# A change to a kernel

A Trainium2 kernel in Tile. Each change is traced through the code before it is run; then its result is given, and at the end why.

## The inputs

From the reference program:

~~~python
kernel_name = 'mk_conv_attn_hybrid_d4_conv_nchw96_3f3673'
~~~

The reference program's inputs, by name, type and shape:

~~~text
x: float32 [4, 96, 64, 64]
L0_conv_Win: float32 [192, 96]
L0_conv_conv_w: float32 [192, 1, 3, 3]
L0_conv_conv_b: float32 [192]
L0_conv_sel_w: float32 [4, 38, 192]
L0_conv_dt_w: float32 [4, 192, 6]
L0_conv_dt_b: float32 [4, 192]
L0_conv_A_logs: float32 [768, 16]
L0_conv_Ds: float32 [768]
L0_conv_ln_g: float32 [192]
L0_conv_ln_b: float32 [192]
L0_conv_Wout: float32 [96, 192]
L1_conv_w1: float32 [576, 96]
L1_conv_g1: float32 [576]
L1_conv_b1: float32 [576]
L1_conv_m1: float32 [576]
L1_conv_v1: float32 [576]
L1_conv_wd: float32 [576, 1, 3, 3]
L1_conv_gd: float32 [576]
L1_conv_bd: float32 [576]
L1_conv_md: float32 [576]
L1_conv_vd: float32 [576]
L1_conv_w2: float32 [96, 576]
L1_conv_g2: float32 [96]
L1_conv_b2: float32 [96]
L1_conv_m2: float32 [96]
L1_conv_v2: float32 [96]
L2_attn_w1: float32 [192, 96]
L2_attn_bn1_gamma: float32 [192]
L2_attn_bn1_beta: float32 [192]
L2_attn_bn1_mean: float32 [192]
L2_attn_bn1_var: float32 [192]
L2_attn_r: float32 [192, 192]
L2_attn_i: float32 [192, 192]
L2_attn_rb: float32 [192]
L2_attn_ib: float32 [192]
L2_attn_w2: float32 [96, 192]
L2_attn_bn2_gamma: float32 [96]
L2_attn_bn2_beta: float32 [96]
L2_attn_bn2_mean: float32 [96]
L2_attn_bn2_var: float32 [96]
L2_ffn_W1: float32 [384, 96]
L2_ffn_b1: float32 [384]
L2_ffn_W2: float32 [96, 384]
L2_ffn_b2: float32 [96]
L3_attn_Wqkv: float32 [96, 288]
L3_attn_bqkv: float32 [288]
L3_attn_Wff: float32 [96, 96]
L3_attn_bff: float32 [96]
L3_ffn_W1: float32 [384, 96]
L3_ffn_b1: float32 [384]
L3_ffn_W2: float32 [96, 384]
L3_ffn_b2: float32 [96]
~~~

## The kernel

This version passes the check below. Parts that the changes do not touch are left out, as marked.

~~~python
from contextlib import ExitStack
import numpy as np
import concourse.bass as bass
import concourse.tile as tile
from concourse import mybir
from concourse._compat import with_exitstack
F32 = mybir.dt.float32
F16 = mybir.dt.float16
F8 = mybir.dt.float8e5
AF = mybir.ActivationFunctionType
ALU = mybir.AluOpType
AX = mybir.AxisListType
PSUM = bass.MemoryType.PSUM
B, C, H, W = 4, 96, 64, 64
L = H * W
K, NS, R, DI = 4, 16, 6, 192
NE = R + 2 * NS
HID, NT1 = 576, 5
FF = 4 * C
CH = 512
NCH = L // CH
RPC = CH // W
NTOK = L // 128
NI, NJ = DI // 32, NS // 4
NE1 = NE + 1
POOL_C = (2, 5, 9, 12, 16, 19, 23)
ROWS1 = [128, 128, 128, 128, 64]
PE_CONV = (0, 1)
COLS = [
    ("convb_a", 1), ("convb_b", 1), ("ds_a", 4), ("ds_b", 4),
    ("lng_a", 1), ("lng_b", 1), ("lnb_a", 1), ("lnb_b", 1), ("alog", 96),
    ("g1", 5), ("b1", 5), ("m1", 5), ("v1", 5), ("gd", 5), ("bd", 5), ("md", 5), ("vd", 5),
    ("wd", 45), ("g2", 1), ("b2", 1), ("m2", 1), ("v2", 1),
    ("bn2_g", 1), ("bn2_b", 1), ("bn2_m", 1), ("bn2_v", 1),
    ("f2_b1", 3), ("f2_b2", 1), ("f3_b1", 3), ("f3_b2", 1), ("bff", 1),
]
ROWS = [
    ("convw", 9 * DI), ("g2", C), ("v2", C),
# ... lines 39 to 46 stand in the diff
        out[name] = slice(at, at + n)
        at += n
    return out, at
COL, NCOL = _offsets(COLS)
ROW, NROW = _offsets(ROWS)
CA, NCA = _offsets(CST_A)
CB, NCB = _offsets(CST_B)
@with_exitstack
def hybrid_kernel(ctx: ExitStack, tc: tile.TileContext, a: dict):
    nc = tc.nc
    mm = nc.tensor.matmul
    act = nc.scalar.activation
    x_mid = tc.dram_tile([B, C, L], F32, name="x_mid")
    small = ctx.enter_context(tc.tile_pool(name="small", bufs=1))
    cols = small.tile([128, NCOL], F32, name="cols")
    nc.sync.dma_start(cols, a["cols"])
    def col(name, i=0, rows=slice(0, 128)):
        at = COL[name].start + i
        return cols[rows, at : at + 1]
    def load_row(pool, name, parts, out=None):
        t = pool.tile([parts, ROW[name].stop - ROW[name].start], F32, name=f"row_{name}") if out is None else out
        nc.sync.dma_start(t, a["rows"][:, ROW[name]].partition_broadcast(parts))
        return t
    def rsqrt(out, var, eps):
# ... lines 71 to 76 stand in the diff
        rsqrt(s, v, eps)
        nc.vector.tensor_mul(s, s, g)
        nc.vector.tensor_mul(t, m, s)
        nc.vector.tensor_sub(t, b, t)
        return s, t
    with tc.tile_pool(name="ca", bufs=1) as ca, tc.tile_pool(name="xa", bufs=1) as xa, tc.tile_pool(
        name="psa", bufs=2, space=PSUM
    ) as psa, tc.tile_pool(name="dr", bufs=3, space=bass.MemoryType.DRAM) as dr:
        def bank(tag, bufs=None):
            return psa.tile([128, CH], F32, name=f"ps_{tag}", tag=tag, bufs=bufs)
# ... lines 87 to 111 stand in the diff
        ds_a = ca.tile([128, 1], F32, name="ds_a")
        ds_b = ca.tile([64, 1], F32, name="ds_b")
        nc.vector.reduce_sum(ds_a, cols[:, COL["ds_a"]], axis=AX.X)
        nc.vector.reduce_sum(ds_b, cols[:64, COL["ds_b"]], axis=AX.X)
        wo_a = ca.tile([128, C], F32, name="wo_a")
# ... lines 117 to 126 stand in the diff
        nc.vector.tensor_copy(wout_bias, p[:C, 0:1])
        nc.vector.tensor_scalar(wo_a, wo_a, col("lng_a"), None, ALU.mult)
        nc.vector.tensor_scalar(wo_b, wo_b, col("lng_b", rows=slice(0, 64)), None, ALU.mult)
# ... lines 130 to 137 stand in the diff
        with tc.tile_pool(name="prep_a", bufs=1) as pp:
            g2r, v2r = load_row(pp, "g2", 128), load_row(pp, "v2", 128)
            rsqrt(v2r, v2r, 1e-5)
            nc.vector.tensor_mul(v2r, v2r, g2r)
            nc.vector.tensor_mul(w2, w2, v2r.unsqueeze(1).to_broadcast([128, NT1, C]))
        def group_norm(xt, xp, wk):
            st = wk.tile([C, NCH, nc.vector.BN_STATS_DIM], F32, name="gn_st")
            for c in range(NCH):
                nc.vector.bn_stats(st[:, c, :], xt[:, c * CH : (c + 1) * CH])
            mv = wk.tile([C, 2], F32, name="gn_mv")
            nc.vector.bn_aggr(mv, st.rearrange("p c s -> p (c s)"))
            grp = cst[:C, CA["grp"]]
            gm = wk.tile([C, 4], F32, name="gn_g")
            p = bank("mm")
            mm(p[:C, 0:1], lhsT=grp, rhs=mv[:, 0:1], start=True, stop=True)
            nc.vector.tensor_copy(gm[:, 0:1], p[:C, 0:1])
            nc.vector.tensor_sub(gm[:, 1:2], mv[:, 0:1], gm[:, 0:1])
            nc.vector.scalar_tensor_tensor(gm[:, 1:2], gm[:, 1:2], gm[:, 1:2], mv[:, 1:2], ALU.mult, ALU.add)
            p = bank("mm")
# ... lines 157 to 165 stand in the diff
            nc.gpsimd.memset(t[:, 0, :], 0.0)
            nc.gpsimd.memset(t[:, H + 1, :], 0.0)
            nc.gpsimd.memset(t[:, 1 : H + 1, 0:1], 0.0)
            nc.gpsimd.memset(t[:, 1 : H + 1, W + 1 : W + 2], 0.0)
# ... lines 170 to 194 stand in the diff
                        scan_chunks(ua, ub, ya, yb, wk)
                    scan_output(xt, ya, yb, wk)
        def split(t):
            return t.rearrange("p (a b) -> p a b", a=RPC)
        def view(t, k, c):
            if k % 2 == 0:
                return split(t[:, c * CH : (c + 1) * CH])
            return t.rearrange("p (h w) -> p w h", h=H)[:, c * RPC : (c + 1) * RPC, :]
        def scan_chunks(ua, ub, ya, yb, wk):
            steps = [(k, n, NCH - 1 - n if k >= 2 else n) for k in range(K) for n in range(NCH)]
            def prepare(at):
                k, _, c = steps[at]
                p = bank("mm")
                mm(p[:NE], lhsT=sel_a[:, k, :], rhs=view(ua, k, c), start=True, stop=False)
                mm(p[:NE], lhsT=sel_b[:, k, :], rhs=view(ub, k, c), start=False, stop=True)
                xd = xds[at % 2]
                nc.scalar.copy(xd[:NE], p[:NE])
                bc = dr.tile([2 * NS, CH], F32, name="dram_bc")
                nc.sync.dma_start(bc, xd[: 2 * NS])
                delta = dr.tile([DI, CH], F32, name="dram_delta")
                du = dr.tile([DI, CH], F32, name="dram_du")
# ... lines 216 to 222 stand in the diff
                    act(z, z, AF.Ln, bias=1.0)
# ... lines 224 to 230 stand in the diff
            def load_states(s, j):
                for name, at in (("B", 4 * j), ("C", NS + 4 * j)):
                    t = wk.tile([128, CH], F32, name=f"rep_{name}", bufs=5)
                    nc.sync.dma_start(t, s["bc"][at : at + 4].unsqueeze(0).to_broadcast([32, 4, CH]))
                    s[name][j] = t
            def load_channels(s, i):
                for name, of in (("d", "delta"), ("g", "du")):
                    t = wk.tile([128, CH], F32, name=f"rep_{name}", bufs=9)
                    src = s[of][32 * i : 32 * i + 32].unsqueeze(1).to_broadcast([32, 4, CH])
                    nc.sync.dma_start(t, src)
                    s[name][i] = t
            def first_loads(s):
                load_states(s, 0)
# ... lines 244 to 252 left out
            for at, (k, n, c) in enumerate(steps):
                nxt = None
                if at + 1 < len(steps):
                    nxt = prepare(at + 1)
                    first_loads(nxt)
                order = slice(None, None, -1) if k >= 2 else slice(None)
                end = 0 if k >= 2 else CH - 1
                after = wk.tile([128, NI * NJ], F32, name="state") if n < NCH - 1 else None
                y01, y2 = bank("y01", 1), bank("y2", 1)
                for j in range(NJ):
                    for i in range(NI):
# ... lines 264 to 266 left out
                        da = bank("da")
                        act(da, cur["d"][i], AF.Exp, scale=aneg[:, av : av + 1])
                        db = wk.tile([128, CH], F32, name="db", bufs=3)
                        nc.gpsimd.tensor_mul(db, cur["g"][i], cur["B"][j])
                        h = wk.tile([128, CH], F32, name="hs") if pool_c else bank("h")
                        nc.vector.tensor_tensor_scan(
                            h[:, order], da[:, order], db[:, order],
                            0.0 if n == 0 else before[:, t : t + 1], ALU.mult, ALU.add,
                        )
                        if after is not None:
                            nc.scalar.copy(after[:, t : t + 1], h[:, end : end + 1])
                        hc = wk.tile([128, CH], F32, name="hc", bufs=3)
                        (nc.gpsimd if pool_c else nc.vector).tensor_mul(hc, h, cur["C"][j])
                        y = y01 if i < 4 else y2
                        q = 32 * (i % 4)
                        mm(y[q : q + 32], lhsT=cst[:, CA["stack"]], rhs=hc, start=j == 0, stop=j == NJ - 1)
                        if nxt is not None and j == NJ - 1 and i < NI // 2:
                            load_channels(nxt, NI // 2 + i)
                    if nxt is not None and j < NJ - 1:
# ... lines 286 to 295 stand in the diff
                for out, lo, hi in ((pa, 0, 128), (pb[:64], 128, DI)):
# ... lines 297 to 328 stand in the diff
                for t in PE_CONV:
                    diag[t] = hp.tile([128, 9, 128], F32, name=f"diag{t}")
                    wd = cols[:, COL["wd"].start + 9 * t : COL["wd"].start + 9 * t + 9]
                    nc.vector.tensor_mul(
                        diag[t], ident.unsqueeze(1).to_broadcast([128, 9, 128]),
                        wd.unsqueeze(2).to_broadcast([128, 9, 128]),
                    )
                h1 = []
                for t, rows in enumerate(ROWS1):
                    h = hp.tile([rows, H + 2, W + 2], F32, name=f"h1_{t}")
                    border(h)
                    h1.append(h)
                for c in range(NCH):
                    for t, rows in enumerate(ROWS1):
                        p = bank("da")
                        mm(p[:rows], lhsT=w1[:, t * 128 : t * 128 + rows], rhs=xt[:, c * CH : (c + 1) * CH],
                           start=True, stop=True)
                        act(h1[t][:, 1 + c * RPC : 1 + (c + 1) * RPC, 1 : W + 1],
                            p[:rows].rearrange("p (a b) -> p a b", a=RPC), AF.Relu,
                            bias=t1[:rows, t : t + 1], scale=s1[:rows, t : t + 1])
                for c in range(NCH):
                    h2 = []
                    for t, rows in enumerate(ROWS1):
                        def tap(i):
                            dy, dx = divmod(i, 3)
                            return h1[t][:, c * RPC + dy : c * RPC + dy + RPC, dx : dx + W]
                        if t in PE_CONV:
                            src = bank("h")
                            for i in range(9):
                                mm(src, lhsT=diag[t][:, i, :], rhs=tap(i), start=i == 0, stop=i == 8)
                        else:
                            src = wk.tile([rows, CH], F32, name="acc")
                            acc = src.rearrange("p (a b) -> p a b", a=RPC)
                            nc.vector.tensor_scalar(acc, tap(0), col("wd", 9 * t, slice(0, rows)), None, ALU.mult)
                            for i in range(1, 9):
                                nc.vector.scalar_tensor_tensor(
                                    acc, tap(i), col("wd", 9 * t + i, slice(0, rows)), acc, ALU.mult, ALU.add
                                )
                        h = wk.tile([rows, CH], F32, name=f"h2_{t}", bufs=2)
                        act(h, src[:rows], AF.Relu, bias=td[:rows, t : t + 1], scale=sd[:rows, t : t + 1])
                        h2.append(h)
                    po = bank("mm")
                    for t, rows in enumerate(ROWS1):
# ... lines 372 to 400 stand in the diff
        with tc.tile_pool(name="prep", bufs=1) as pp:
            w1t = pp.tile([C, DI], F32, name="w1t")
            nc.sync.dma_start(w1t, a["wa1_t"])
# ... lines 404 to 425 stand in the diff
                nc.sync.dma_start(w2f, a[f"{n}_w2_t"])
                nc.vector.tensor_copy(wq1, w1f, saturate=False)
                nc.vector.tensor_copy(wq2, w2f, saturate=False)
                at = COL[f"{n}_b1"].start
# ... lines 430 to 466 stand in the diff
            (nc.vector.tensor_copy if turn[0] else nc.scalar.copy)(out, src)
        def spectral(xt):
            layer_norm(xt, xn)
            for hh in range(2):
                hs = slice(hh * C, (hh + 1) * C)
                d = big.tile([128, C, 64], F32, name="d", tag="big")
                tok = xn.rearrange("p (a b) -> p b a", b=64)
                for g in range(16):
                    p = bank()
                    for e in range(4):
                        for s in (0, 64):
                            mm(p[s : s + 64, e * C : (e + 1) * C], lhsT=tok[:, g * 4 + e, :], rhs=wa1[:, hs],
                               start=True, stop=True)
                    nc.vector.scalar_tensor_tensor(
                        d[:, :, g * 4 : g * 4 + 4].rearrange("p h n -> p n h"),
# ... lines 482 to 487 stand in the diff
                    for e in range(8):
                        for s in (0, 64):
                            mm(p[s : s + 64, e * 64 : (e + 1) * 64], lhsT=d[:, g * 8 + e, :], rhs=r1[:, s : s + 64],
                               start=True, stop=True)
                    evacuate(z[:, :, g * 8 : g * 8 + 8].rearrange("p k h -> p h k"),
                             p.rearrange("p (h k) -> p h k", h=8))
                f = big.tile([128, C, 64], F32, name="f", tag="big")
                for g in range(16):
# ... lines 496 to 503 stand in the diff
                for g in range(C // 8):
                    p = bank()
                    for e in range(8):
                        for s in (0, 64):
                            mm(p[s : s + 64, e * 64 : (e + 1) * 64], lhsT=f[:, g * 8 + e, :], rhs=r2[:, s : s + 64],
# ... lines 509 to 521 stand in the diff
                    cs = slice(c * CH, (c + 1) * CH)
# ... lines 523 to 533 stand in the diff
                kv = wk.tile([128, 2 * C], F32, name="kv", bufs=3)
                evacuate(kv, p[:, : 2 * C])
                mm(pg[:C, :C], lhsT=kv[:, C : 2 * C], rhs=kv[:, :C], start=t == 0, stop=t == NTOK - 1)
            vk = wk.tile([C, C], F32, name="vk")
            nc.vector.tensor_mul(vk, pg[:C, :C], cst[:C, CB["mask"]])
            p = bank()
            mm(p[:C, :C], lhsT=vk, rhs=wff, start=True, stop=True)
            m1 = wk.tile([C, C], F32, name="m1")
# ... lines 542 to 559 stand in the diff
                hq = wk.tile([128, 3, CH], F8, name="hq")
                for m in range(3):
                    p = bank()
                    mm(p, lhsT=wq1[:, m * 128 : (m + 1) * 128], rhs=xq[:, cs], start=True, stop=True)
                    acc = wk.tile([128, CH], F16, name="acc16", bufs=3)
                    nc.scalar.copy(acc, p)
                    nc.vector.tensor_scalar(acc, acc, bq[:, m : m + 1], 0.0, ALU.add, ALU.max)
                    nc.gpsimd.tensor_copy(hq[:, m, :], acc, saturate=False)
                p = bank()
                for m in range(3):
                    mm(p[:C], lhsT=wq2[:, m, :], rhs=hq[:, m, :], start=m == 0, stop=m == 2)
# ... lines 571 to 582 stand in the diff
            feed_forward(xt, ffn[1], a["out"][b])
def _constants():
    f = np.float32
    i64 = np.arange(64)
    def pack(fields, width, values):
        out = np.zeros((128, width), f)
        for name, v in values.items():
            s = fields[name]
            out[: v.shape[0], s] = v
        return out
    cen = np.eye(DI) - 1.0 / DI
    cst_a = pack(CA, NCA, {
# ... lines 595 to 612 stand in the diff
    etab = np.concatenate([np.concatenate([c, -s], 2), np.concatenate([s, c], 2)], 0)
    gtab = np.concatenate([c, -s], 0)
    return {"cst_a": cst_a, "cst_b": cst_b, "etab": etab.astype(f), "gtab": gtab.astype(f)}
def _layout(v):
    def column(x):
        x = np.asarray(x)
        x = x.reshape(x.shape[0], -1)
        return np.pad(x, ((0, 128 - x.shape[0]), (0, 0)))
    def tiles(x, n):
# ... lines 622 to 627 stand in the diff
    l3 = {k[8:]: np.asarray(x) for k, x in v.items() if k.startswith("L3_attn_")}
    ff = {"f2": {k[7:]: np.asarray(x) for k, x in v.items() if k.startswith("L2_ffn_")},
          "f3": {k[7:]: np.asarray(x) for k, x in v.items() if k.startswith("L3_ffn_")}}
    ds = l0["Ds"].reshape(K, DI).T
    cols = {
        "convb_a": l0["conv_b"][:128], "convb_b": l0["conv_b"][128:],
        "ds_a": ds[:128], "ds_b": ds[128:],
        "lng_a": l0["ln_g"][:128], "lng_b": l0["ln_g"][128:],
        "lnb_a": l0["ln_b"][:128], "lnb_b": l0["ln_b"][128:],
        "alog": l0["A_logs"].reshape(K, NI, 32, NJ, 4).transpose(2, 4, 0, 1, 3).reshape(128, 96),
        "wd": tiles(l1["wd"].reshape(HID, 9), NT1),
        "bn2_g": l2["bn2_gamma"], "bn2_b": l2["bn2_beta"], "bn2_m": l2["bn2_mean"], "bn2_v": l2["bn2_var"],
        "bff": l3["bff"],
    }
    for n in ("g1", "b1", "m1", "v1", "gd", "bd", "md", "vd"):
        cols[n] = tiles(l1[n], NT1)
    for n in ("g2", "b2", "m2", "v2"):
        cols[n] = l1[n]
    for n, w in ff.items():
        cols[f"{n}_b1"] = tiles(w["b1"], 3)
        cols[f"{n}_b2"] = w["b2"]
    rows = {
        "convw": l0["conv_w"].reshape(DI, 9).T, "g2": l1["g2"], "v2": l1["v2"],
        "bn1_g": l2["bn1_gamma"], "bn1_b": l2["bn1_beta"], "bn1_m": l2["bn1_mean"], "bn1_v": l2["bn1_var"],
        "bn2_g": l2["bn2_gamma"], "bn2_v": l2["bn2_var"],
        "rd": np.diagonal(l2["r"]), "id": np.diagonal(l2["i"]),
# ... lines 654 to 677 stand in the diff
def kernel(**inputs):
    import concourse.bacc as bacc
    from concourse.bass_utils import run_bass_kernel_spmd
    arrays = _layout(inputs)
    nc = bacc.Bacc("TRN2", target_bir_lowering=False, num_devices=1)
    a = {
        n: nc.dram_tensor(f"in_{n}", x.shape, mybir.dt.from_np(x.dtype), kind="ExternalInput").ap()
        for n, x in arrays.items()
    }
    a["out"] = nc.dram_tensor("out", (B, C, L), F32, kind="ExternalOutput").ap()
    with tile.TileContext(nc) as tc:
        hybrid_kernel(tc, a)
    r = run_bass_kernel_spmd(nc, [{f"in_{n}": x for n, x in arrays.items()}], core_ids=[0])
    return r.results[0]["out"].reshape(B, C, H, W)
~~~

## The check

Each version is built for the chip and then run in the instruction-level simulator with its race detector on. The run must end, and the outputs must be finite and agree with the reference within bounds. A version can fail by a data race, a semaphore race, a deadlock, NaN or inf, wrong values, a read of memory that it has not written, or a refusal by the build. The simulator fills memory that was never written with NaN and refuses most reads of bytes that still belong to an earlier tile. Tile gives a tile its slot at its first write; tiles of one tag take their slots in the order in which the code first writes them, while other ready work may be reordered; a deadlock over slots is found when the kernel is built.

## Change 1, to the kernel above

~~~diff
--- before.py
+++ after.py
@@ -39,8 +39,8 @@
     ("bn1_g", DI), ("bn1_b", DI), ("bn1_m", DI), ("bn1_v", DI), ("bn2_g", C), ("bn2_v", C),
     ("rd", DI), ("id", DI),
 ]
-CST_A = [("ident", 128), ("cen_a", DI), ("cen_b", DI), ("stack", 32), ("grp", C), ("ones", 1)]
-CST_B = [("ident", 128), ("cen", C), ("ones", 1), ("r1", 128), ("r2", 128), ("mask", C), ("ri", 128)]
+CST_A = [("ident", 128), ("cen_a", DI), ("cen_b", DI), ("stack", 32), ("grp", C), ("mean_a", C), ("mean_b", C)]
+CST_B = [("cen", C), ("mean", C), ("r1", 128), ("r2", 128), ("mask", C)]
 def _offsets(fields):
     at, out = 0, {}
     for name, n in fields:
@@ -71,6 +71,9 @@
         nc.vector.tensor_scalar(out, var, eps, None, ALU.add)
         act(out, out, AF.Sqrt)
         nc.vector.reciprocal(out, out)
+    def rsqrt_wide(out, var, eps):
+        act(out, var, AF.Ln, bias=eps)
+        act(out, out, AF.Exp, scale=-0.5)
     def bn_fold(pool, g, b, m, v, eps, name):
         s = pool.tile(list(g.shape), F32, name=f"{name}_s")
         t = pool.tile(list(g.shape), F32, name=f"{name}_t")
@@ -87,25 +90,27 @@
         cst = ca.tile([128, NCA], F32, name="cst_a")
         nc.sync.dma_start(cst, a["cst_a"])
         ident = cst[:, CA["ident"]]
-        ones = cst[:, CA["ones"]]
-        win = ca.tile([C, DI], F32, name="win")
+        eps = ca.tile([128, 1], F32, name="eps_a")
+        nc.gpsimd.memset(eps, 1e-5)
+        win = ca.tile([128, DI], F32, name="win")
         nc.sync.dma_start(win, a["win_t"])
         sel_a = ca.tile([128, K, NE], F32, name="sel_a")
         nc.sync.dma_start(sel_a, a["sel_a"])
-        sel_b = ca.tile([64, K, NE], F32, name="sel_b")
+        sel_b = ca.tile([128, K, NE], F32, name="sel_b")
         nc.sync.dma_start(sel_b, a["sel_b"])
-        dtw = ca.tile([NE1, K, DI], F32, name="dtw")
-        nc.sync.dma_start(dtw[2 * NS : NE1], a["dtw_t"])
-        xds = [ca.tile([NE1, CH], F32, name=f"xd{i}") for i in range(2)]
+        dtw = ca.tile([128, K, DI], F32, name="dtw")
+        nc.sync.dma_start(dtw, a["dtw_t"])
+        xds = [ca.tile([128, CH], F32, name=f"xd{i}") for i in range(2)]
         for t in xds:
+            nc.gpsimd.memset(t, 0.0)
             nc.gpsimd.memset(t[2 * NS : NE1], 1.0)
-        w1 = ca.tile([C, HID], F32, name="w1")
+        w1 = ca.tile([128, HID], F32, name="w1")
         nc.sync.dma_start(w1, a["w1_t"])
         w2 = ca.tile([128, NT1, C], F32, name="w2")
         nc.sync.dma_start(w2, a["w2_t"])
-        taps = ca.tile([C, 9, DI], F32, name="taps")
-        load_row(ca, "convw", C, taps.rearrange("p t d -> p (t d)"))
-        nc.vector.tensor_mul(taps, taps, win.unsqueeze(1).to_broadcast([C, 9, DI]))
+        taps = ca.tile([128, 9, DI], F32, name="taps")
+        load_row(ca, "convw", 128, taps.rearrange("p t d -> p (t d)"))
+        nc.vector.tensor_mul(taps, taps, win.unsqueeze(1).to_broadcast([128, 9, DI]))
         aneg = ca.tile([128, 96], F32, name="aneg")
         act(aneg, cols[:, COL["alog"]], AF.Exp)
         nc.vector.tensor_scalar(aneg, aneg, -1.0, None, ALU.mult)
@@ -117,10 +122,12 @@
         wo_b = ca.tile([64, C], F32, name="wo_b")
         nc.sync.dma_start(wo_a, a["wout_t"][0:128])
         nc.sync.dma_start(wo_b, a["wout_t"][128:DI])
-        cen_a, cen_b = cst[:, CA["cen_a"]], cst[:64, CA["cen_b"]]
+        cen_a, cen_b = cst[:, CA["cen_a"]], cst[:, CA["cen_b"]]
+        mean_a, mean_b = cst[:, CA["mean_a"]], cst[:, CA["mean_b"]]
         wout_bias = ca.tile([C, 1], F32, name="wout_bias")
         wc_a = ca.tile([128, C], F32, name="wc_a")
-        wc_b = ca.tile([64, C], F32, name="wc_b")
+        wc_b = ca.tile([128, C], F32, name="wc_b")
+        nc.gpsimd.memset(wc_b, 0.0)
         p = bank("mm")
         mm(p[:C, 0:1], lhsT=wo_a, rhs=col("lnb_a"), start=True, stop=False)
         mm(p[:C, 0:1], lhsT=wo_b, rhs=col("lnb_b", rows=slice(0, 64)), start=False, stop=True)
@@ -130,8 +137,8 @@
         for wc, lo, hi in ((wc_a, 0, 128), (wc_b, 128, DI)):
             p = bank("mm")
             mm(p[: hi - lo, :C], lhsT=cen_a[:, lo:hi], rhs=wo_a, start=True, stop=False)
-            mm(p[: hi - lo, :C], lhsT=cen_b[:, lo:hi], rhs=wo_b, start=False, stop=True)
-            nc.vector.tensor_copy(wc, p[: hi - lo, :C])
+            mm(p[: hi - lo, :C], lhsT=cen_b[:64, lo:hi], rhs=wo_b, start=False, stop=True)
+            nc.vector.tensor_copy(wc[: hi - lo], p[: hi - lo, :C])
         s1, t1 = bn_fold(ca, *(cols[:, COL[n]] for n in ("g1", "b1", "m1", "v1")), 1e-5, "bn_1")
         sd, td = bn_fold(ca, *(cols[:, COL[n]] for n in ("gd", "bd", "md", "vd")), 1e-5, "bn_d")
         _, t2 = bn_fold(ca, *(cols[:C, COL[n]] for n in ("g2", "b2", "m2", "v2")), 1e-5, "bn_2")
@@ -157,9 +164,10 @@
             mm(p[:C, 0:1], lhsT=grp, rhs=gm[:, 1:2], start=True, stop=True)
             rsqrt(gm[:, 2:3], p[:C, 0:1], 1e-5)
             nc.vector.scalar_tensor_tensor(gm[:, 3:4], gm[:, 0:1], -1.0, gm[:, 2:3], ALU.mult, ALU.mult)
-            border(xp)
+            border(xp[:C])
+            nc.gpsimd.memset(xp[C:], 0.0)
             nc.vector.tensor_scalar(
-                xp[:, 1 : H + 1, 1 : W + 1], xt.rearrange("p (h w) -> p h w", h=H),
+                xp[:C, 1 : H + 1, 1 : W + 1], xt.rearrange("p (h w) -> p h w", h=H),
                 gm[:, 2:3], gm[:, 3:4], ALU.mult, ALU.add,
             )
         def border(t):
@@ -170,25 +178,34 @@
         def scan_block(xt):
             with tc.tile_pool(name="u", bufs=1) as up:
                 ua = up.tile([128, L], F32, name="ua")
-                ub = up.tile([64, L], F32, name="ub")
+                ub = up.tile([128, L], F32, name="ub")
+                nc.gpsimd.memset(ub[64:], 0.0)
                 with tc.tile_pool(name="gn", bufs=1) as gp:
-                    xp = gp.tile([C, H + 2, W + 2], F32, name="xp")
-                    group_norm(xt, xp, gp)
-                    for c in range(NCH):
-                        pa, pb = bank("mm"), bank("da")
+                    xp = gp.tile([128, H + 2, W + 2], F32, name="xp")
+                    group_norm(xt[:C], xp, gp)
+                    for c in range(0, NCH, 2):
+                        pa, pb = (bank("mm"), bank("mm")), bank("da")
                         for t in range(9):
                             dy, dx = divmod(t, 3)
-                            rhs = xp[:, c * RPC + dy : c * RPC + dy + RPC, dx : dx + W]
-                            mm(pa, lhsT=taps[:, t, 0:128], rhs=rhs, start=t == 0, stop=t == 8)
-                            mm(pb[:64], lhsT=taps[:, t, 128:DI], rhs=rhs, start=t == 0, stop=t == 8)
-                        cs = slice(c * CH, (c + 1) * CH)
-                        act(ua[:, cs], pa, AF.Silu, bias=col("convb_a"))
-                        last_silu = act(ub[:, cs], pb[:64], AF.Silu, bias=col("convb_b", rows=slice(0, 64)))
+                            rhs = [
+                                xp[:, e * RPC + dy : e * RPC + dy + RPC, dx : dx + W] for e in (c, c + 1)
+                            ]
+                            for e in (0, 1):
+                                mm(pa[e], lhsT=taps[:, t, 0:128], rhs=rhs[e], start=t == 0, stop=t == 8)
+                            for e in (0, 1):
+                                mm(pb[64 * e : 64 * e + 64], lhsT=taps[:, t, 128:DI], rhs=rhs[e],
+                                   start=t == 0, stop=t == 8)
+                        for e in (0, 1):
+                            cs = slice((c + e) * CH, (c + e + 1) * CH)
+                            act(ua[:, cs], pa[e], AF.Silu, bias=col("convb_a"))
+                            last_silu = act(ub[:64, cs], pb[64 * e : 64 * e + 64], AF.Silu,
+                                            bias=col("convb_b", rows=slice(0, 64)))
                 with tc.tile_pool(name="y", bufs=1) as yp, tc.tile_pool(name="wk", bufs=2) as wk:
                     ya = yp.tile([128, L], F32, name="ya")
-                    yb = yp.tile([64, L], F32, name="yb")
+                    yb = yp.tile([128, L], F32, name="yb")
+                    nc.gpsimd.memset(yb[64:], 0.0)
                     nc.vector.tensor_scalar(ya, ua, ds_a, None, ALU.mult)
-                    nc.vector.tensor_scalar(yb, ub, ds_b, None, ALU.mult)
+                    nc.vector.tensor_scalar(yb[:64], ub[:64], ds_b, None, ALU.mult)
                     with tc.issue_after(last_silu.ins):
                         tables = nc.scalar.preload_act_table_set("natural_log_exp_and_others")
                     with tc.issue_after(tables.ins):
@@ -216,7 +233,7 @@
                 for u, lo, hi in ((ua, 0, 128), (ub, 128, DI)):
                     m = hi - lo
                     p = bank("mm")
-                    mm(p[:m], lhsT=dtw[2 * NS : NE1, k, lo:hi], rhs=xd[2 * NS : NE1], start=True, stop=True)
+                    mm(p[:m], lhsT=dtw[:, k, lo:hi], rhs=xd, start=True, stop=True)
                     z = wk.tile([m, CH], F32, name=f"z{lo}", bufs=1)
                     act(z, p[:m], AF.Abs)
                     act(z, z, AF.Exp, scale=-1.0)
@@ -224,7 +241,7 @@
                     d = wk.tile([m, CH], F32, name=f"delta{lo}", bufs=1)
                     nc.vector.scalar_tensor_tensor(d, p[:m], 0.0, z, ALU.max, ALU.add)
                     g = wk.tile([m, CH], F32, name=f"du{lo}", bufs=1)
-                    nc.vector.tensor_mul(split(g), split(d), view(u, k, c))
+                    nc.vector.tensor_mul(split(g), split(d), view(u[:m], k, c))
                     nc.sync.dma_start(delta[lo:hi], d)
                     nc.sync.dma_start(du[lo:hi], g)
                 return {"bc": bc, "delta": delta, "du": du, "B": {}, "C": {}, "d": {}, "g": {}}
@@ -286,10 +303,9 @@
                         load_states(nxt, j + 1)
                 before = after
                 nc.vector.tensor_add(view(ya, k, c), view(ya, k, c), split(y01))
-                nc.vector.tensor_add(view(yb, k, c), view(yb, k, c), split(y2[0:64]))
+                nc.vector.tensor_add(view(yb[:64], k, c), view(yb[:64], k, c), split(y2[0:64]))
                 cur = nxt
         def scan_output(xt, ya, yb, wk):
-            pv = bank("y2", 1)
             for c in range(NCH):
                 cs = slice(c * CH, (c + 1) * CH)
                 pa, pb = bank("mm"), bank("da")
@@ -297,32 +313,19 @@
                     mm(out, lhsT=cen_a[:, lo:hi], rhs=ya[:, cs], start=True, stop=False)
                     mm(out, lhsT=cen_b[:, lo:hi], rhs=yb[:, cs], start=False, stop=True)
                 qa = wk.tile([128, CH], F32, name="qa", tag="rep_d", bufs=9)
-                qb = wk.tile([64, CH], F32, name="qb", tag="rep_g", bufs=9)
+                qb = wk.tile([128, CH], F32, name="qb", tag="rep_g", bufs=9)
                 act(qa, pa, AF.Square)
-                act(qb, pb[:64], AF.Square)
-                for t in range(CH // 128):
-                    at = c * (CH // 128) + t
-                    ts = slice(t * 128, (t + 1) * 128)
-                    mm(pv[:, at : at + 1], lhsT=qa[:, ts], rhs=ones, start=True, stop=False)
-                    mm(pv[:, at : at + 1], lhsT=qb[:, ts], rhs=ones[:64], start=False, stop=True)
-            r = wk.tile([128, NTOK], F32, name="ln_r")
-            rsqrt(r, pv[:, :NTOK], 1e-5)
-            for c in range(NCH):
-                cs = slice(c * CH, (c + 1) * CH)
-                pr = bank("da")
-                spread(pr, r, c, C)
-                rb = wk.tile([C, CH], F32, name="rb", tag="db", bufs=3)
-                nc.scalar.copy(rb, pr[:C])
-                po = bank("mm")
+                act(qb[:64], pb[:64], AF.Square)
+                v = bank("h")
+                mm(v[:C], lhsT=mean_a, rhs=qa, start=True, stop=False)
+                mm(v[:C], lhsT=mean_b[:64], rhs=qb[:64], start=False, stop=True)
+                r = wk.tile([C, CH], F32, name="rb", tag="db", bufs=3)
+                rsqrt_wide(r, v[:C], eps[:C])
+                po = bank("y01", 1)
                 mm(po[:C], lhsT=wc_a, rhs=ya[:, cs], start=True, stop=False)
                 mm(po[:C], lhsT=wc_b, rhs=yb[:, cs], start=False, stop=True)
-                nc.vector.tensor_mul(rb, rb, po[:C])
-                nc.vector.scalar_tensor_tensor(xt[:, cs], rb, wout_bias, xt[:, cs], ALU.add, ALU.add)
-        def spread(out, r, c, m):
-            for t in range(CH // 128):
-                at = c * (CH // 128) + t
-                mm(out[:m, t * 128 : (t + 1) * 128], lhsT=r[:, at : at + 1].to_broadcast([128, m]),
-                   rhs=ident, start=True, stop=True)
+                nc.vector.tensor_mul(r, r, po[:C])
+                nc.vector.scalar_tensor_tensor(xt[:C, cs], r, wout_bias, xt[:C, cs], ALU.add, ALU.add)
         def conv_block(b, xt):
             with tc.tile_pool(name="h1", bufs=1) as hp, tc.tile_pool(name="wk1", bufs=3) as wk:
                 diag = {}
@@ -372,29 +375,34 @@
                         mm(po[:C], lhsT=w2[:rows, t, :], rhs=h2[t], start=t == 0, stop=t == NT1 - 1)
                     o = wk.tile([C, CH], F32, name="o1")
                     cs = slice(c * CH, (c + 1) * CH)
-                    nc.vector.scalar_tensor_tensor(o, po[:C], t2, xt[:, cs], ALU.add, ALU.add)
+                    nc.vector.scalar_tensor_tensor(o, po[:C], t2, xt[:C, cs], ALU.add, ALU.add)
                     nc.sync.dma_start(x_mid[b, :, cs], o)
+        xt = xa.tile([128, L], F32, name="xt")
+        nc.gpsimd.memset(xt[C:], 0.0)
         for b in range(B):
-            xt = xa.tile([C, L], F32, name="xt")
-            nc.sync.dma_start(xt, a["x"][b])
+            nc.sync.dma_start(xt[:C], a["x"][b])
             scan_block(xt)
             conv_block(b, xt)
     with tc.tile_pool(name="cb", bufs=1) as cb, tc.tile_pool(name="xb", bufs=2) as xb, tc.tile_pool(
         name="xn", bufs=1
     ) as xnp, tc.tile_pool(name="big", bufs=2) as big, tc.tile_pool(name="wkb", bufs=2) as wk, tc.tile_pool(
-        name="psb", bufs=6, space=PSUM
+        name="psb", bufs=4, space=PSUM
     ) as psb:
         def bank(tag="mm", bufs=None):
             return psb.tile([128, CH], F32, name=f"psb_{tag}", tag=tag, bufs=bufs)
         cst = cb.tile([128, NCB], F32, name="cst_b")
         nc.sync.dma_start(cst, a["cst_b"])
-        ident, r1, r2 = cst[:, CB["ident"]], cst[:, CB["r1"]], cst[:, CB["r2"]]
-        cen, ones = cst[:C, CB["cen"]], cst[:C, CB["ones"]]
+        r1, r2 = cst[:, CB["r1"]], cst[:, CB["r2"]]
+        cen, mean = cst[:, CB["cen"]], cst[:, CB["mean"]]
+        eps = cb.tile([128, 1], F32, name="eps_b")
+        nc.gpsimd.memset(eps, 1e-5)
+        nc.scalar.preload_act_table_set("natural_log_exp_and_others")
         etab = cb.tile([128, 64, 128], F32, name="etab")
         gtab = cb.tile([128, 64, 64], F32, name="gtab")
         nc.sync.dma_start(etab, a["etab"])
         nc.sync.dma_start(gtab, a["gtab"])
-        wa1 = cb.tile([C + 1, DI], F32, name="wa1")
+        wa1 = cb.tile([128, DI], F32, name="wa1")
+        nc.gpsimd.memset(wa1, 0.0)
         rdid = cb.tile([128, DI], F32, name="rdid")
         load_row(cb, "rd", 64, rdid[0:64])
         load_row(cb, "id", 64, rdid[64:128])
@@ -404,22 +412,24 @@
             s, t = bn_fold(pp, *(load_row(pp, n, C + 1) for n in ("bn1_g", "bn1_b", "bn1_m", "bn1_v")), 1e-5, "bna")
             nc.vector.tensor_mul(wa1[0:C], w1t, s[0:C])
             nc.vector.tensor_copy(wa1[C : C + 1], t[C : C + 1])
-            wa2 = cb.tile([C, 2, C], F32, name="wa2")
+            wa2 = cb.tile([128, 2, C], F32, name="wa2")
             nc.sync.dma_start(wa2, a["wa2_t"])
-            g, v = load_row(pp, "bn2_g", C), load_row(pp, "bn2_v", C)
+            g, v = load_row(pp, "bn2_g", 128), load_row(pp, "bn2_v", 128)
             rsqrt(v, v, 1e-5)
             nc.vector.tensor_mul(v, v, g)
-            nc.vector.tensor_mul(wa2, wa2, v.unsqueeze(1).to_broadcast([C, 2, C]))
+            nc.vector.tensor_mul(wa2, wa2, v.unsqueeze(1).to_broadcast([128, 2, C]))
         _, ta2 = bn_fold(cb, *(cols[:C, COL[n]] for n in ("bn2_g", "bn2_b", "bn2_m", "bn2_v")), 1e-5, "bnb")
-        rib = cb.tile([2, 2, DI], F32, name="rib")
-        nc.sync.dma_start(rib, a["rib"])
+        rib = cb.tile([128, DI], F32, name="rib")
+        for at in (0, 1):
+            nc.sync.dma_start(rib[64 * at : 64 * at + 1], a["rib"][at : at + 1])
+            nc.vector.tensor_scalar(rib[64 * at : 64 * at + 1], rib[64 * at : 64 * at + 1], 64.0, None, ALU.mult)
         ffn = []
         for n in ("f2", "f3"):
-            wq1 = cb.tile([C, FF], F8, name=f"{n}_w1q")
+            wq1 = cb.tile([128, FF], F8, name=f"{n}_w1q")
             wq2 = cb.tile([128, 3, C], F8, name=f"{n}_w2q")
             bq = cb.tile([128, 4], F32, name=f"{n}_bq")
             with tc.tile_pool(name=f"prep_{n}", bufs=1) as pp:
-                w1f = pp.tile([C, FF], F32, name="w1f")
+                w1f = pp.tile([128, FF], F32, name="w1f")
                 w2f = pp.tile([128, 3, C], F32, name="w2f")
                 b8 = pp.tile([128, 4], F8, name="b8")
                 nc.sync.dma_start(w1f, a[f"{n}_w1_t"])
@@ -430,37 +440,37 @@
                 nc.vector.tensor_copy(b8, cols[:, at : at + 4], saturate=False)
                 nc.vector.tensor_copy(bq, b8)
             ffn.append((wq1, wq2, bq))
-        wkv = cb.tile([C + 1, 2 * C], F32, name="wkv")
+        wkv = cb.tile([128, 2 * C], F32, name="wkv")
         nc.sync.dma_start(wkv, a["wkv"])
         wq = cb.tile([C, C + 1], F32, name="wq")
         nc.sync.dma_start(wq, a["wq_t"])
         wff = cb.tile([C, C], F32, name="wff")
         nc.sync.dma_start(wff, a["wff"])
-        xn = xnp.tile([C + 1, L], F32, name="xn")
+        xn = xnp.tile([128, L], F32, name="xn")
+        nc.gpsimd.memset(xn[C:], 0.0)
         nc.gpsimd.memset(xn[C : C + 1], 1.0)
+        xq = xnp.tile([128, L], F8, name="xq")
+        nc.gpsimd.memset(xq[C:], 0.0)
+        for _ in range(2):
+            t = xb.tile([128, L], F32, name="xt")
+            nc.gpsimd.memset(t[C:], 0.0)
+            t = wk.tile([128, CH], F32, name="sq")
+            nc.gpsimd.memset(t[C:], 0.0)
         def layer_norm(xt, out):
-            pv = bank("acc", 2)
             for c in range(NCH):
                 cs = slice(c * CH, (c + 1) * CH)
-                p = bank()
+                p = bank("cen", 3)
                 mm(p[:C], lhsT=cen, rhs=xt[:, cs], start=True, stop=True)
-                q = wk.tile([C, CH], F32, name="sq")
-                act(q, p[:C], AF.Square)
-                nc.vector.tensor_copy(xn[:C, cs], p[:C])
-                for t in range(CH // 128):
-                    at = c * (CH // 128) + t
-                    mm(pv[:, at : at + 1], lhsT=q[:, t * 128 : (t + 1) * 128], rhs=ones, start=True, stop=True)
-            r = wk.tile([128, NTOK], F32, name="ln_r")
-            rsqrt(r, pv[:, :NTOK], 1e-5)
-            for c in range(NCH):
-                cs = slice(c * CH, (c + 1) * CH)
-                p = bank()
-                for t in range(CH // 128):
-                    at = c * (CH // 128) + t
-                    mm(p[:C, t * 128 : (t + 1) * 128], lhsT=r[:, at : at + 1].to_broadcast([128, C]),
-                       rhs=ident, start=True, stop=True)
-                nc.vector.tensor_tensor(out[:C, cs], xn[:C, cs], p[:C], ALU.mult,
+                q = wk.tile([128, CH], F32, name="sq")
+                act(q[:C], p[:C], AF.Square)
+                v = bank()
+                mm(v[:C], lhsT=mean, rhs=q, start=True, stop=True)
+                r = wk.tile([C, CH], F32, name="ln_r")
+                rsqrt_wide(r, v[:C], eps[:C])
+                nc.vector.tensor_tensor(out[:C, cs], r, p[:C], ALU.mult,
                                         **({"saturate": False} if out.dtype == F8 else {}))
+        ys = big.tile([128, 64, 64], F32, name="y", tag="y", bufs=1)
+        nc.gpsimd.memset(ys[C:], 0.0)
         turn = [0]
         def evacuate(out, src):
             turn[0] ^= 1
@@ -482,6 +492,10 @@
                         p[:, : 4 * C].rearrange("p (n h) -> p n h", n=4), 0.0,
                         rdid[:, hs].unsqueeze(1).to_broadcast([128, 4, C]), ALU.max, ALU.mult,
                     )
+                    if g == 0:
+                        for at in (0, 64):
+                            first = d[at : at + 1, :, 0]
+                            nc.vector.tensor_add(first, first, rib[at : at + 1, hs])
                 z = big.tile([128, 64, C], F32, name="z", tag="big")
                 for g in range(C // 8):
                     p = bank()
@@ -496,8 +510,7 @@
                     p = bank()
                     for e in range(4):
                         o = p[:, e * C : (e + 1) * C]
-                        mm(o, lhsT=cst[:2, CB["ri"]], rhs=rib[:, 0, hs], start=True, stop=False)
-                        mm(o, lhsT=etab[:, g * 4 + e, :], rhs=z[:, g * 4 + e, :], start=False, stop=True)
+                        mm(o, lhsT=etab[:, g * 4 + e, :], rhs=z[:, g * 4 + e, :], start=True, stop=True)
                     act(f[:, :, g * 4 : g * 4 + 4].rearrange("p h k -> p k h"),
                         p[:, : 4 * C].rearrange("p (k h) -> p k h", k=4), AF.Relu)
                 v = big.tile([128, 64, C], F32, name="v", tag="big")
@@ -509,13 +522,13 @@
                                start=True, stop=True)
                     evacuate(v[:, :, g * 8 : g * 8 + 8].rearrange("p n h -> p h n"),
                              p.rearrange("p (h n) -> p h n", h=8))
-                y = big.tile([C, 64, 64], F32, name="y", tag="y", bufs=1)
+                y = ys
                 for g in range(8):
                     p = bank()
                     for e in range(8):
                         mm(p[:C, e * 64 : (e + 1) * 64], lhsT=v[:, g * 8 + e, :], rhs=gtab[:, g * 8 + e, :],
                            start=True, stop=True)
-                    evacuate(y[:, :, g * 8 : g * 8 + 8].rearrange("p a b -> p b a"),
+                    evacuate(y[:C, :, g * 8 : g * 8 + 8].rearrange("p a b -> p b a"),
                              p[:C].rearrange("p (b a) -> p b a", b=8))
                 yf = y.rearrange("p a b -> p (a b)")
                 for c in range(NCH):
@@ -523,11 +536,13 @@
                     p = bank()
                     mm(p[:C], lhsT=wa2[:, hh, :], rhs=yf[:, cs], start=True, stop=True)
                     nc.vector.scalar_tensor_tensor(
-                        xt[:, cs], p[:C], ta2 if hh == 0 else 0.0, xt[:, cs], ALU.add, ALU.add
+                        xt[:C, cs], p[:C], ta2 if hh == 0 else 0.0, xt[:C, cs], ALU.add, ALU.add
                     )
+        m2s = cb.tile([128, C], F32, name="m2")
+        nc.gpsimd.memset(m2s, 0.0)
         def attention(xt):
             layer_norm(xt, xn)
-            pg = bank("acc", 2)
+            pg = bank("acc", 1)
             for t in range(NTOK):
                 p = bank()
                 mm(p[:, : 2 * C], lhsT=xn[:, t * 128 : (t + 1) * 128], rhs=wkv, start=True, stop=True)
@@ -542,18 +557,17 @@
             nc.vector.tensor_copy(m1, p[:C, :C])
             p = bank()
             mm(p[: C + 1, :C], lhsT=wq, rhs=m1, start=True, stop=True)
-            m2 = wk.tile([C + 1, C], F32, name="m2")
-            nc.vector.tensor_copy(m2, p[: C + 1, :C])
+            m2 = m2s
+            nc.vector.tensor_copy(m2[: C + 1], p[: C + 1, :C])
             for c in range(NCH):
                 cs = slice(c * CH, (c + 1) * CH)
                 p = bank()
                 mm(p[:C], lhsT=m2, rhs=xn[:, cs], start=True, stop=True)
                 nc.vector.scalar_tensor_tensor(
-                    xt[:, cs], p[:C], col("bff", rows=slice(0, C)), xt[:, cs], ALU.add, ALU.add
+                    xt[:C, cs], p[:C], col("bff", rows=slice(0, C)), xt[:C, cs], ALU.add, ALU.add
                 )
         def feed_forward(xt, weights, out=None):
             wq1, wq2, bq = weights
-            xq = wk.tile([C, L], F8, name="xq", bufs=1)
             layer_norm(xt, xq)
             for c in range(NCH):
                 cs = slice(c * CH, (c + 1) * CH)
@@ -571,12 +585,12 @@
                 acc = wk.tile([C, CH], F16, name="out16")
                 nc.scalar.copy(acc, p[:C])
                 nc.vector.tensor_scalar(acc, acc, bq[:C, 3:4], None, ALU.add)
-                nc.vector.tensor_add(xt[:, cs], xt[:, cs], acc)
+                nc.vector.tensor_add(xt[:C, cs], xt[:C, cs], acc)
                 if out is not None:
-                    nc.sync.dma_start(out[:, cs], xt[:, cs])
+                    nc.sync.dma_start(out[:, cs], xt[:C, cs])
         for b in range(B):
-            xt = xb.tile([C, L], F32, name="xt")
-            nc.sync.dma_start(xt, x_mid[b])
+            xt = xb.tile([128, L], F32, name="xt")
+            nc.sync.dma_start(xt[:C], x_mid[b])
             spectral(xt)
             feed_forward(xt, ffn[0])
             attention(xt)
@@ -595,18 +609,15 @@
         "ident": np.eye(128), "cen_a": cen[:128], "cen_b": cen[128:],
         "stack": np.repeat(np.eye(32), 4, 0),
         "grp": np.kron(np.eye(32), np.full((3, 3), 1.0 / 3.0)),
-        "ones": np.full((128, 1), 1.0 / DI),
+        "mean_a": np.full((128, C), 1.0 / DI), "mean_b": np.full((64, C), 1.0 / DI),
     })
     th = 2 * np.pi * np.outer(i64, i64) / 64
     c, s = np.cos(th), np.sin(th)
     r1 = np.block([[c, -s], [s, c]])
     r2 = np.block([[c, s], [-s, c]])
-    ri = np.zeros((2, 128))
-    ri[0, :64] = 1.0
-    ri[1, 64:] = 1.0
     cst_b = pack(CB, NCB, {
-        "ident": np.eye(128), "cen": np.eye(C) - 1.0 / C, "ones": np.full((C, 1), 1.0 / C),
-        "r1": r1, "r2": r2, "mask": np.kron(np.eye(6), np.full((16, 16), 0.25)), "ri": ri,
+        "cen": np.eye(C) - 1.0 / C, "mean": np.full((C, C), 1.0 / C),
+        "r1": r1, "r2": r2, "mask": np.kron(np.eye(6), np.full((16, 16), 0.25)),
     })
     phi = 2 * np.pi * (i64[:, None, None] * i64[None, :, None] / 4096 + i64[:, None, None] * i64[None, None, :] / 64)
     c, s = np.cos(phi) / 64, np.sin(phi) / 64
@@ -622,6 +633,8 @@
         x = np.asarray(x)
         x = np.pad(x, [(0, n * 128 - x.shape[0])] + [(0, 0)] * (x.ndim - 1))
         return np.moveaxis(x.reshape(n, 128, *x.shape[1:]), 0, 1)
+    def rows128(x, first=0):
+        return np.pad(x, [(first, 128 - first - x.shape[0])] + [(0, 0)] * (x.ndim - 1))
     l0 = {k[8:]: np.asarray(x) for k, x in v.items() if k.startswith("L0_conv_")}
     l1 = {k[8:]: np.asarray(x) for k, x in v.items() if k.startswith("L1_conv_")}
     l2 = {k[8:]: np.asarray(x) for k, x in v.items() if k.startswith("L2_attn_")}
@@ -654,24 +667,23 @@
     }
     selw = np.roll(l0["sel_w"], -R, 1).transpose(2, 0, 1)
     wqkv, bqkv = l3["Wqkv"], l3["bqkv"]
-    rib = np.stack([l2["rb"], l2["ib"]])
     out = {
         "x": np.asarray(v["x"]).reshape(B, C, L),
         "cols": np.concatenate([column(cols[n]) for n, _ in COLS], 1),
         "rows": np.concatenate([np.asarray(rows[n]).reshape(1, -1) for n, _ in ROWS], 1),
-        "win_t": l0["Win"].T,
-        "sel_a": selw[:128], "sel_b": selw[128:],
-        "dtw_t": np.concatenate([l0["dt_w"].transpose(2, 0, 1), l0["dt_b"][None]], 0),
+        "win_t": rows128(l0["Win"].T),
+        "sel_a": selw[:128], "sel_b": rows128(selw[128:]),
+        "dtw_t": rows128(np.concatenate([l0["dt_w"].transpose(2, 0, 1), l0["dt_b"][None]], 0), 2 * NS),
         "wout_t": l0["Wout"].T,
-        "w1_t": l1["w1"].T, "w2_t": tiles(l1["w2"].T, NT1),
-        "wa1_t": l2["w1"].T, "wa2_t": l2["w2"].T.reshape(2, C, C).transpose(1, 0, 2),
-        "rib": np.stack([rib, rib], 1),
-        "wkv": np.concatenate([wqkv[:, C:], bqkv[None, C:]], 0),
+        "w1_t": rows128(l1["w1"].T), "w2_t": tiles(l1["w2"].T, NT1),
+        "wa1_t": l2["w1"].T, "wa2_t": rows128(l2["w2"].T.reshape(2, C, C).transpose(1, 0, 2)),
+        "rib": np.stack([l2["rb"], l2["ib"]]),
+        "wkv": rows128(np.concatenate([wqkv[:, C:], bqkv[None, C:]], 0)),
         "wq_t": np.concatenate([wqkv[:, :C], bqkv[None, :C]], 0).T,
         "wff": l3["Wff"],
     }
     for n, w in ff.items():
-        out[f"{n}_w1_t"] = w["W1"].T
+        out[f"{n}_w1_t"] = rows128(w["W1"].T)
         out[f"{n}_w2_t"] = tiles(w["W2"].T, 3)
     out.update(_constants())
     return {k: np.ascontiguousarray(x) for k, x in out.items()}
~~~

### Trace

1. The hunks in diff order.
 - Constants: `ident` and `ones` go from CST_B; `mean_a`, `mean_b`, `mean` come in.
 - `rsqrt_wide` uses Ln then Exp.
 - Phase A setup: `win`, `sel_b`, `dtw`, `xds`, `w1`, `taps`, `wc_b` become 128 rows, with memsets or padded inputs.
 - `group_norm`: `xp` gets 128 rows, `xp[C:]` is zeroed.
 - `scan_block`: `ub`, `yb` get 128 rows; the convolution takes two chunks per trip, with both `pb` halves in one "da" bank.
 - `prepare`: the dt matmul uses K=128.
 - `scan_output`: variance through `mean_a`/`mean_b`, banks "h" and "y01".
 - Phase A `xt`: one tile before the batch loop.
 - Phase B: `psb` bufs 6 to 4, tag "cen" with 3, "acc" with 1; `rib` at partitions 0 and 64; persistent `xq`, `ys`, `m2s`; a two-trip loop that zeroes rows 96.. of tags "xt" and "sq".
 - `layer_norm`: K=128 on `xt` and `q`.
 - `spectral`: the bias matmul is replaced by an add into `d`.
 - Host: `rows128` padding.

2. Phase A, K=128 operands. Who writes rows beyond the data? `taps` is `load_row(..., 128)` times `win`, which is padded to 128 by `rows128`. `xp[C:]` is zeroed on 32 rows from 96. `sel_b` is padded, and `ub[64:]` and `yb[64:]` are zeroed inside the same tiles, per batch. `xds` are zeroed whole, then rows 32..38 are set to 1. `nc.scalar.copy(xd[:NE], p[:NE])` with NE=38 leaves row 38 at 1, the bias row; `dtw_t` places 7 rows at 32. Rows 0..31 of `dtw` are zero against finite B and C values. `wc_b` is memset before its copy, and `cen_b` rows 64.. are zeros from `pack`. Every operand is written under its own tile.

3. The paired convolution. Do the two groups in one "da" bank spoil each other's accumulation? `pb[64 * e : 64 * e + 64]` covers quadrants 0-1 for e=0 and 2-3 for e=1. The Trainium skill's PSUM page says that a first matmul clears the bits of its bank only on the quadrants that it writes, and that groups in different quadrants are independent. At t=0 e=1 clears quadrants 2-3; at t=1 e=0 still finds its bits set. `pa` holds two separate "mm" banks, exactly bufs 2; the next trip (c=2) waits on their two Silus, which do not depend on it. No cycle arises. The trips c=0, 2, 4, 6 reach chunks 0..7.

4. PSUM count in phase A: mm 2, da 2, h 2, y01 1, y2 1 = 8 banks. In `scan_output`, "h" and "y01" reuse existing tags after the scan, so the count stays 8. `mean_b[:64]` with `qb[:64]` reads only written rows. `rsqrt_wide(r, v[:C], eps[:C])`: `eps` is memset at setup, and Ln takes a variance plus 1e-5, which is positive. (var+eps)^-0.5 is the value wanted. `mean_a` holds 1/DI in all 96 columns, so the variance comes out already spread over 96 rows.

5. Phase A `xt`: `nc.gpsimd.memset(xt[C:], 0.0)` and the loads of `xt[:C]` address one tile. Later reads other than the conv matmul's take `xt[:C]`. The conv matmul `rhs=xt[:, cs]` with `w1` of 128 rows reads zeros above 96. The next batch's load overlaps earlier reads of the same tile, which Tile orders.

6. Phase B PSUM: mm 4, cen 3, acc 1 = 8 banks. In `layer_norm`, `p` ("cen") lives until the `tensor_tensor`, while `v` sits in "mm"; three chunks can be in flight. `pg` is held alone in "acc" while the loop uses "mm". This fits.

7. The bias in `spectral`. Is adding 64·rb at one point of `d` the same as the old constant? `first = d[at : at + 1, :, 0]` changes the element with first index 0 and free index 0, at partition 0 (real) and 64 (imaginary). The transform by `r1` gives 1 at every frequency from index 0 (cos 0 = 1, sin 0 = 0); it lands at index 0 of `z`, where the `etab` factor is 1/64. 64·rb/64 = rb at every frequency. Partition 64 does likewise for the imaginary part. The values agree.

8. Phase B persistent operands. `xn[C:]` is zeroed, then row 96 set to 1; `xq[C:]`, `ys[C:]` and `m2s` are zeroed in the tiles later read. `wa1` is memset whole before its writes; `wkv`, `wq1`, `wa2` are loaded from padded inputs. `cen` and `mean` are zero-padded to 128 rows.

9. Phase B `xt`. The preparation is
 `for _ in range(2): t = xb.tile([128, L], F32, name="xt"); nc.gpsimd.memset(t[C:], 0.0)`.
 With `xb` bufs=2, the first writes put tile #1 in slot 0 and tile #2 in slot 1. Then in the batch loop `xt = xb.tile([128, L], F32, name="xt")` is a fresh tile #3, and its first write `nc.sync.dma_start(xt[:C], x_mid[b])` takes a slot back from #1 or #2. That writes rows 0..95 only. Does any line write rows 96..127 of tile #3 before a read? The only writers of `xt` after it are `xt[:C, cs]` adds. The first reader is in `layer_norm`: `mm(p[:C], lhsT=cen, rhs=xt[:, cs], start=True, stop=True)`, all 128 rows. Rows 96..127 hold zeros physically, but those bytes were written under tile #1 and belong to it. The simulator refuses most reads of bytes that still belong to an earlier tile.

10. Could the zeroed tile and the read tile be the same object? `t` is rebound at once to a "sq" tile and never passed on; `xt` comes from a new `tile()` call for every b. So they differ. `cen` rows of zero do not help, since the refusal is of the read and not of its effect.

11. The "sq" tag has the same form: `wk` bufs=2, two preparation tiles, then `q = wk.tile([128, CH], F32, name="sq")`, `act(q[:C], ...)`, and `mm(v[:C], lhsT=mean, rhs=q, ...)` reads 128 rows. This follows the `xt` read, in the same chunk c=0.

12. Is there a race beside it? The load into tile #3 waits for the release of tile #1, which comes after its memset, and the matmul waits for the load. The order holds, so ownership is the only defect.

13. Weighing. Phase A's riskiest points, the shared `pb` bank and the padded operands, close on the quadrant rule and on memsets in the same tile. Phase B's `xt` read at b=0, c=0 touches 32 rows that no write under that tile has reached, on every schedule; `sq` repeats it just after. The forecast is a refused read of stale tile bytes at the first `layer_norm`.

Verdict before the run: it reads memory that it has not written, or goes out of bounds (chance of passing: 8 in 100).

### Result

The version read memory that it had not written, or went out of bounds.

~~~text
RuntimeError: Attempt to read data for sbuf tensor xt_44902 (id: 11001) accessed memory that's potentially conflicting with
  - xt_44890 (line 455, id: 10995)
~~~

## Trying a fix

Steps 9 to 11 found it: the read tile is xt_44902 (id 11001), the earlier owner xt_44890 (line 455, id 10995). The repair must make the zeroed tiles the ones later read, for "xt" and "sq" alike; keeping both pairs preserves the one-time zeroing.

~~~diff
--- before.py
+++ after.py
@@ -452,8 +452,7 @@
         xq = xnp.tile([128, L], F8, name="xq")
         nc.gpsimd.memset(xq[C:], 0.0)
-        for _ in range(2):
-            t = xb.tile([128, L], F32, name="xt")
-            nc.gpsimd.memset(t[C:], 0.0)
-            t = wk.tile([128, CH], F32, name="sq")
+        xts = [xb.tile([128, L], F32, name="xt") for _ in range(2)]
+        sqs = [wk.tile([128, CH], F32, name="sq") for _ in range(2)]
+        for t in xts + sqs:
             nc.gpsimd.memset(t[C:], 0.0)
         def layer_norm(xt, out):
@@ -462,5 +461,5 @@
                 p = bank("cen", 3)
                 mm(p[:C], lhsT=cen, rhs=xt[:, cs], start=True, stop=True)
-                q = wk.tile([128, CH], F32, name="sq")
+                q = sqs[c % 2]
                 act(q[:C], p[:C], AF.Square)
                 v = bank()
@@ -590,5 +589,5 @@
                     nc.sync.dma_start(out[:, cs], xt[:C, cs])
         for b in range(B):
-            xt = xb.tile([128, L], F32, name="xt")
+            xt = xts[b % 2]
             nc.sync.dma_start(xt[:C], x_mid[b])
             spectral(xt)
~~~

The matmuls in `layer_norm` now read rows 96 to 127 of the tiles that the memsets wrote, and only rows 0 to 95 are rewritten. Each tag holds two tiles in two slots, so space is unchanged and no third tile waits for a release. Reuse by `b % 2` and `c % 2` is ordered by access dependencies. The remaining risk is a numerical or ownership fault in later phase B code that the first refusal hid; the traced shapes and constants make it small. Chance of passing: 87 in 100.

The patched version passed the check.

The run confirms that tiles zeroed once and reused through `xts[b % 2]` and `sqs[c % 2]` pass; the patched version was not run on a chip. The patch cures the ownership fault, adds no order that two slots per tag did not already impose, and gives up no part of the change. The `sq` hunk is not proven by itself, since no run tested it alone. No other printed place shows the slip.

## Why change 1 failed

The deciding rule is the check's: most reads of bytes that still belong to an earlier tile are refused, this matmul's among them, whatever values they hold. Before the change, `xt` and the `sq` tile had C rows, all written before the read, so no row depended on an earlier tile.

On a chip the values should be right (not run). Only `xt` tiles use the `xb` slots, nothing rewrites rows 96..127, the load waits for the old tile's release, and `cen` is zero there. Only the checker objects.

The trace in hindsight. Steps 9 and 11 decided it: the load covers 96 of the 128 rows that the matmul reads, and `sq` has the same form. Step 10 closed the question of whether the zeroed tile and the read tile could be one object. The recounts of steps 4, 6 and 7 agree: PSUM is 2+2+2+1+1 = 8 banks in the first phase and 4+3+1 = 8 in the second, and the bias 64·rb/64 gives rb. The refusal settled the `xt` ownership and did not reach `sq`; the patched version mends both together. It passes with the paired convolution, the padding and the bias add kept, so those doubts close for the simulator only.

To carry over. When operands are padded to 128 rows and the padding is zeroed once ahead of a loop, check that the loop reads the same tile object, or zeroes the padding again under each new tile before the read. A new `tile()` call of that tag owns only what is written under it, even if the slot still holds the zeros.
